# A change to a kernel

A Trainium2 kernel in raw Bass. Each change is traced through the code before it is run; then its result is given, and at the end why.

## The inputs

The reference program's inputs, by name, type and shape:

~~~text
x: float32 [2, 1024, 640]
ctx_768: float32 [2, 2048, 384]
L0_xattn_Wq: float32 [640, 640]
L0_xattn_Wk: float32 [384, 640]
L0_xattn_Wv: float32 [384, 640]
L0_xattn_Wq_ca: float32 [4, 640]
L0_xattn_Wk_ca: float32 [384, 640]
L0_xattn_Wv_ca: float32 [384, 640]
L0_xattn_Wout: float32 [640, 640]
L0_xattn_b_out: float32 [640]
~~~

## The kernel

This version passes the check below. Parts that the changes do not touch are left out, as marked.

~~~python
from contextlib import ExitStack
from dataclasses import dataclass
from typing import Callable
import concourse.bass as bass
from concourse import mybir
import numpy as np
F32 = mybir.dt.float32
F32R = mybir.dt.float32r
ALU = mybir.AluOpType
ACT = mybir.ActivationFunctionType
AX = mybir.AxisListType.X
P = 128
B, SQ, HID = 2, 1024, 640
SKV, CD, NT = 2048, 384, 4
SK = SKV - NT
NH = 8
D = HID // NH
# ... lines 18 to 24 stand in the diff
LASTK = SK - (KT - 1) * P
ST = SQ // P
G = B * NH
DA = D + 1
LO_A = P - D
LO_B = D - LO_A
SHIFT = D + LO_B
RING = 5
MAX_FROM = 6
PB = 4
PF = 3
NA = 3
MXN = ST * SKV // CH
STEPS = MXN + 1
PHASE = 512
FIRST_PIECES = (2, 3, 2, 3, 3, 2, 3, 3, 2, 3, 3, 3)
# ... lines 41 to 47 stand in the diff
    return np.linspace(0, CD - 1, SQ).astype(np.int64)
def token_row(h):
    return 32 * (h % 4) + 16 * (h // 4)
def quarter(h):
    return slice(32 * (h % 4), 32 * (h % 4 + 1))
def products(a, b):
    return ((a[0], b[0]), (a[0], b[1]), (a[1], b[0]))
@dataclass
class Stage:
    sync: Callable
    gpsimd: Callable
    scalar: Callable
    vector: Callable
    tensor: Callable
# ... lines 62 to 64 left out
    def sb(self, name, shape, dt=F32):
        return self.stack.enter_context(self.nc.sbuf_tensor(name, shape, dt))
# ... lines 67 to 78 left out
    def sem(self, name):
        return self.sems.enter_context(self.nc.semaphore(name))
class Heads:
    def __init__(self, s, spare, spare2, b1, eye, mrow):
        sb, sem = s.sb, s.sem
        self.a = [sb(f"a{r}", [P, SKV + SQ], F32R) for r in range(2)]
        self.b = [sb("b0", [P, SKV + SQ], F32R), b1]
# ... lines 86 to 98 left out
        self.o_raw = [spare2[0:DA, 0:SQ], spare[0:DA, 0:SQ]]
        self.den = [None, sb("den1", [P, ST])]
        self.rden = [None, sb("rden1", [P, ST])]
        self.rbc = spare[0:D, SQ:2 * SQ]
# ... lines 103 to 107 left out
        self.s_full, self.e_done, self.ph_done = sem("at_s_full"), sem("at_exp"), sem("at_ph")
# ... lines 109 to 112 left out
    def second(self, s):
        s.align("small_pad")
        self.a.append(s.sb("a2", [P, SKV + SQ], F32R))
# ... lines 116 to 119 left out
    def queries_a(self, g):
        return self.a[g % NA][:, SKV:SKV + SQ]
    def keys_b(self, g):
        return self.b[g % 2][:, 0:SKV]
    def queries_b(self, g):
        return self.b[g % 2][:, SKV:SKV + SQ]
# ... lines 126 to 159 left out
    def score_piece(self, pe, mx_ps, g, k):
        n = g * STEPS + k
        to = mx_ps[n % 2]
# ... lines 163 to 166 left out
        if k < MXN:
            qt, c = divmod(k, SKV // CH)
            w = min(CH, SK - c * CH)
            pe.matmul(to[:, 0:w], self.queries_a(g)[:, qt * P:(qt + 1) * P], self.keys_a(g)[:, c * CH:c * CH + w],
                      start=True, stop=True).then_inc(self.mx_full, 1)
        else:
# ... lines 173 to 175 left out
            pe.matmul(to[0:ST, 0:P], self.mneg[:, g % 2, :], self.eye[:], start=True, stop=True
                      ).then_inc(self.mx_full, 1)
    def max_piece(self, dve, mx_ps, g, k):
        n = g * STEPS + k
        at = mx_ps[n % 2]
        dve.wait_ge(self.mx_full, n + 1)
        if k < MXN:
            qt, c = divmod(k, SKV // CH)
# ... lines 184 to 198 left out
    def spread(self, eng, scratch, g):
# ... lines 200 to 209 left out
        eng.dma_start(self.rbc[:, None, :], scratch["rden"][None, g:g + 1, :].to_broadcast([D, 1, SQ])
# ... lines 211 to 221 left out
def project(nc, outer, kept, w, d, scratch):
    NS = SKV // CH
    NQ = SQ // CH
    with ExitStack() as stack:
        s = Scope(nc, stack, outer.sems)
# ... lines 227 to 242 left out
        ring_out = [outer.sem(f"pj_ring_out{i}") for i in range(RING)]
        v_out = [outer.sem(f"pj_v_out{i}") for i in range(2)]
# ... lines 245 to 255 left out
        n_k = KC * HID
# ... lines 257 to 321 left out
        def sync(sp):
# ... lines 323 to 329 left out
            for b in range(B):
                nr = ns = 0
                for n, (kind, c, m) in enumerate(jobs):
# ... lines 333 to 343 left out
                    if kind in "kq":
                        hi, lo = ring[nr % RING]
                        to = scratch["kh"], scratch["kl"]
                        if kind == "q":
                            to = scratch["qh"], scratch["ql"]
                        at = (bass.ds(b * HID + m * P, P), slice(c * CH, (c + 1) * CH))
                        sp.wait_ge(hi_done, b * NSP + ns + 1)
                        sp.dma_start(to[0][at], hi[:].bitcast(F32)).then_inc(ring_out[nr % RING], 16)
                        sp.wait_ge(done, b * NJ + n + 1 + 8)
                        sp.dma_start(to[1][at], lo[:].bitcast(F32)).then_inc(ring_out[nr % RING], 16)
# ... lines 354 to 356 left out
                    if kind == "v" and m[0] == CH // P - 1:
# ... lines 358 to 362 left out
                        for i, to in enumerate((scratch["vh"], scratch["vl"])):
                            sp.dma_start(to[some, :, at:at + CH // P * DA].rearrange("h p n -> p h n"),
                                         v_t[:, i, u].rearrange("p h t d -> p h (t d)")
                                         ).then_inc(v_out[u], 16)
        def scalar(act):
# ... lines 368 to 371 left out
            def split_ctx(b, c):
                act.wait_ge(ctx_in[c % 2], (b * (NS // 2) + c // 2 + c % 2) * 16)
                act.wait_ge(full, b * NJ + read_ctx(c - 2))
                act.activation(ctx_s[c % 2][0][:], ctx_f[c % 2][:, 0], ACT.Copy).then_inc(ctx_hi, 1)
            def split_x(b, q):
# ... lines 377 to 381 left out
                act.activation(x_s[0][:], x_f[:, 0], ACT.Copy).then_inc(x_hi, 1)
# ... lines 383 to 389 left out
            for k in range(KC):
                act.wait_ge(ctx0_in[k], 16)
                act.activation(ctx_s[0][0][:, k, :], ctx_f[0][:, 0, k, :], ACT.Copy).then_inc(ctx0_hi, 1)
                act.wait_ge(wk_in[k], 16)
                act.activation(w["wk"][0][:, k, :], stages[0][1][:, k, :], ACT.Copy).then_inc(wk_hi, 1)
            def split_w(n):
                name, stage = stages[n]
                act.wait_ge(w_in[n], 16)
                act.activation(w[name][0][:], stage, ACT.Copy).then_inc(w_hi, 1)
# ... lines 399 to 401 left out
            for b in range(B):
                nr = 0
                for n, (kind, c, m) in enumerate(jobs):
# ... lines 405 to 423 left out
                    if kind == "v":
# ... lines 425 to 430 left out
                        act.activation(v_pair[0][:, u, :, t, 0:D],
                                       banks[n % 8][:, 0:HALF].rearrange("p (h d) -> p h d", d=D), ACT.Copy
                                       ).then_inc(hi_done, 1)
                    elif kind == "u":
                        if b == 0 and c == 0:
                            act.wait_ge(marks_in, 16)
                        dst = u_all[:, bass.ds(b * SQ + c * CH, CH)]
                        act.activation(dst, banks[n % 8][:], ACT.Identity, bias=marks[:, 2:3], scale=marks[:, 0:1]
                                       ).then_inc(hi_done, 1)
                    else:
                        act.wait_ge(ring_out[nr % RING], (b * (NR // RING) + nr // RING + 1) * 32)
                        act.activation(ring[nr % RING][0][:], banks[n % 8][:], ACT.Copy).then_inc(hi_done, 1)
                        nr += 1
        def vector(dve):
            def split_ctx(b, c):
                dve.wait_ge(ctx_hi, b * NS + c)
                hi, lo = ctx_s[c % 2]
                dve.tensor_tensor(lo[:], ctx_f[c % 2][:, 0], hi[:].bitcast(F32), ALU.subtract).then_inc(ctx_lo, 1)
            def split_x(b, q):
                dve.wait_ge(x_hi, b * NQ + q + 1)
                hi, lo = x_s
                dve.tensor_tensor(lo[:], x_f[:, 0], hi[:].bitcast(F32), ALU.subtract).then_inc(x_lo, 1)
# ... lines 453 to 462 left out
            for k in range(KC):
                hi, lo = ctx_s[0]
                dve.wait_ge(ctx0_hi, k + 1)
                dve.tensor_tensor(lo[:, k, :], ctx_f[0][:, 0, k, :], hi[:, k, :].bitcast(F32),
                                  ALU.subtract).then_inc(ctx0_lo, 1)
                hi, lo = w["wk"]
                dve.wait_ge(wk_hi, k + 1)
                dve.tensor_tensor(lo[:, k, :], stages[0][1][:, k, :], hi[:, k, :].bitcast(F32),
                                  ALU.subtract).then_inc(wk_lo, 1)
            def split_w(n):
                name, stage = stages[n]
                dve.wait_ge(w_hi, n)
                dve.tensor_tensor(w[name][1][:], stage, w[name][0][:].bitcast(F32),
                                  ALU.subtract).then_inc(w_lo, 1)
# ... lines 477 to 479 left out
            for b in range(B):
                nr = ns = 0
                for n, (kind, c, m) in enumerate(jobs):
# ... lines 483 to 505 left out
                    if kind == "v":
                        t, u = m
                        at = (slice(None), u, slice(None), t, slice(0, D))
                        dve.tensor_tensor(v_pair[1][at], bank[:, 0:HALF].rearrange("p (h d) -> p h d", d=D),
                                          v_pair[0][at].bitcast(F32), ALU.subtract).then_inc(done, 1)
                    elif kind == "u":
                        if b == 0 and c == 0:
                            dve.wait_ge(marks_in, 16)
                        dst = u_all[:, bass.ds(b * SQ + c * CH, CH)]
                        dve.scalar_tensor_tensor(out=dst, in0=bank[:], scalar=marks[:, 1:2], in1=dst.bitcast(F32),
                                                 op0=ALU.mult, op1=ALU.add).then_inc(done, 1)
                    else:
                        hi, lo = ring[nr % RING]
                        dve.tensor_tensor(lo[:], bank[:], hi[:].bitcast(F32), ALU.subtract).then_inc(done, 1)
                        nr += 1
                    ns += 1
        def tensor(pe):
            def first_keys():
                for k in range(KC):
                    for i, (a, y) in enumerate(products(w["wk"], ctx_s[0])):
# ... lines 526 to 532 left out
                        for m in range(MC):
                            mm = pe.matmul(banks[m][:], a[:, k, m * P:(m + 1) * P], y[:, k, :],
                                           start=k == 0 and i == 0, stop=k == KC - 1 and i == 2)
                            if k == KC - 1 and i == 2:
                                mm.then_inc(full, 1)
            pe.sem_inc(done, 8)
            pe.sem_inc(full, NJ)
            for b in range(B):
                for n, (kind, c, m) in enumerate(jobs):
# ... lines 542 to 553 left out
                    if kind == "m":
# ... lines 555 to 559 left out
                        pe.matmul(bank[:], ca[quarter(h), at:at + (P - 1) * KC + 1:KC],
                                  u_all[quarter(h), bass.ds(b * SQ + u * CH, CH)], start=True, stop=True
# ... lines 562 to 564 left out
                    mm = None
                    for k in range(nk):
                        if kind == "k":
                            pairs = [(a[:, k, m * P:(m + 1) * P], y[:, k, :])
                                     for a, y in products(w["wk"], ctx_s[c % 2])]
                            to = bank[:]
                        elif kind == "v":
                            t, u = m
                            pairs = [(a[:, k, t * P:(t + 1) * P], y[:, k, u * HALF:(u + 1) * HALF])
                                     for a, y in products(ctx_s[c % 2], w["wv"])]
                            to = bank[:, 0:HALF]
                        elif kind == "q":
                            pairs = [(a[:, k, m * P:(m + 1) * P], y[:, k, :]) for a, y in products(w["wq"], x_s)]
                            to = bank[:]
                        else:
                            pairs = [(a[:, k, :], y[:, k, :]) for a, y in products(w["wqca"], x_s)]
                            to = bank[:]
                        for i, (a, y) in enumerate(pairs):
                            mm = pe.matmul(to, a, y, start=k == 0 and i == 0, stop=k == nk - 1 and i == 2)
                    mm.then_inc(full, 1)
        def written(eng):
# ... lines 586 to 590 left out
        def evicted(pe, left):
            pe.wait_ge(done, B * NJ + 8 - left)
        return Stage(sync, gpsimd, scalar, vector, tensor), written, evicted
def spread_tokens(act, kept, to, b, h):
    at = (b * 2 + h // 4) * CD
    return act.activation(to[:, h * CD:(h + 1) * CD], kept["ca"][:, at:at + CD].bitcast(F32), ACT.Copy,
                          scale=kept["marks"][:, 5 + h % 4:6 + h % 4])
def shift_tokens(eng, kept, ca, b):
    for h in range(NH):
        r = token_row(h) + 3 * NT
# ... lines 601 to 603 left out
def tokens(nc, outer, kept, at, written, evicted, d, scratch):
    with ExitStack() as stack:
        s = Scope(nc, stack, outer.sems)
        wqT = kept["wqT"]
        wout = wqT
        wkca, wvca, caT, mask = kept["wkca"], kept["wvca"], kept["caT"], kept["mask"]
        s.align("heads_pad")
        ca = [s.sb("ca0", [P, NH * CD], F32R), kept["ca1"]]
        xn = [s.sb("xn0", [P, ST, NH, DA]), kept["xn1"]]
        s.align("xn0_pad")
        onehot_f = kept["ca_f"][:, 0:SQ]
# ... lines 615 to 622 stand in the diff
        s2 = s.sb("s2", [P, B, KC, HT])
        t2 = s.sb("t2", [P, B, KC * NH])
        r2 = s.sb("r2", [P, B, KC * NH])
        f_ps = [s.psum(f"f_ps{i}", [P, CH]) for i in range(2)]
        s_ps = [s.psum(f"s_ps{i}", [P, 2, CH]) for i in range(2)]
        acc_t = [s.psum(f"acc_t_ps{i}", [P, CH]) for i in range(2)]
        acc_ps = [a[0:DA, 0:CD] for a in acc_t]
        t_ps = [a[:, CD:CD + KC * (HT + 2)].rearrange("p (c n) -> p c n", c=KC) for a in acc_t]
        wqT_in, wout_in = kept["wqT_in"], s.sem("tk_wout_in")
        tok_full, tok_done, bd_done = s.sem("tk_tok_full"), s.sem("tk_tok"), s.sem("tk_bd")
        wk2_in, wk2_full, wk2_done = s.sem("tk_wk2_in"), s.sem("tk_wk2_full"), s.sem("tk_wk2")
        vw_full, vw_hi, vw_done = s.sem("tk_vw_full"), s.sem("tk_vw_hi"), s.sem("tk_vw")
        ca0_done = s.sem("tk_ca0")
        pairs = ST // 2
        xn_in = [[s.sem(f"tk_xn_in{j}") for j in range(pairs)], kept["xn1_in"]]
        oh_in, oh_done, eye_in = s.sem("tk_onehot_in"), s.sem("tk_onehot"), s.sem("tk_eye_in")
        ntop_in = kept["ntop_in"]
# ... lines 640 to 645 stand in the diff
        spans = []
        for c in range(KC):
            q = np.flatnonzero(idx // P == c)
            lo, hi = int(q[0]), int(q[-1]) + 1
            cuts = [lo, CH, hi] if lo < CH < hi else [lo, hi]
            spans += [(c, a, z) for a, z in zip(cuts, cuts[1:])]
        order = (1, 0)
        heads = [(b, h) for b in order for h in range(NH)]
        rows = lambda a: a.rearrange("(m p) n -> p m n", p=P)
        def maxima(k):
            k -= MAX_FROM * pairs
# ... lines 657 to 659 left out
        def sync(sp):
            xv = d["x_ones"].rearrange("b (t p) (h d) -> b p t h d", p=P, d=DA)
            def values(b):
                for t in range(ST):
                    sp.dma_start(xn[b][:, t], xv[b, :, t]).then_inc(xn_in[b][t // 2], 16)
            written(sp)
# ... lines 666 to 668 left out
            sp.dma_start(wout[:], rows(d["wout"])).then_inc(wout_in, 16)
            at.load_a(sp, scratch, 0)
            values(0)
            sp.wait_ge(kept["ca_lo"], 1)
            sp.dma_start(onehot_f, d["onehot"]).then_inc(oh_in, 16)
            sp.wait_ge(at.kb_ones, 1)
            at.load_b(sp, scratch, 0)
            at.load_v(sp, scratch, 0)
            at.load_a(sp, scratch, 1)
            sp.wait_ge(ca0_done, NH)
            shift_tokens(sp, kept, ca[0], 0)
# ... lines 680 to 685 stand in the diff
            pool.wait_ge(at.one_done, 1)
            pool.wait_ge(eye_in, 16)
            pool.tensor_tensor(at.eye[:], eye_f[:], at.one[:].to_broadcast([P, P]), ALU.mult).then_inc(at.eye_done, 1)
            pool.wait_ge(oh_in, 16)
            pool.tensor_tensor(onehot[:], onehot_f, at.one[:].to_broadcast([P, SQ]), ALU.mult).then_inc(oh_done, 1)
        def scalar(act):
            def raw_out(n):
                act.wait_ge(pv_done, (n + 1) * pairs)
                if n >= 2:
                    act.wait_ge(t_full, n - 1)
                act.activation(raw[n % 2][:], acc_ps[n % 2], ACT.Copy).then_inc(raw_done, 1)
            def exp2(i):
# ... lines 698 to 713 stand in the diff
                    act.wait_ge(s_full, k + 1)
                    if k >= 3:
                        act.wait_ge(pv_done, k - 2)
                    act.activation(p1[k % 3][:], s_ps[k % 2][:, :, 0:CD], ACT.Exp,
                                   scale=SCALE).then_inc(e_done, 1)
                    if j == 1 and n:
                        raw_out(n - 1)
                    if n in (2, 3):
                        spread_tokens(act, kept, ca[0], 0, (n - 2) * pairs + j).then_inc(ca0_done, 1)
                if n == NH:
# ... lines 724 to 735 stand in the diff
                steps[0] += 1
                ins.then_inc(step, 1)
                dve.wait_ge(step, steps[0])
            def fold(n):
                b, h = heads[n]
                dve.wait_ge(t_full, n + 1)
                chained(dve.reciprocal(rden[:, n % 2, :], t_ps[n % 2][:, :, HT]))
                for c in range(KC):
                    r = rden[:, n % 2, c:c + 1]
                    if h == 0:
                        chained(dve.tensor_scalar(s2[:, b, c, :], t_ps[n % 2][:, c, 0:HT], r, None, ALU.mult))
                    else:
                        chained(dve.scalar_tensor_tensor(out=s2[:, b, c, :], in0=t_ps[n % 2][:, c, 0:HT], scalar=r,
                                                         in1=s2[:, b, c, :], op0=ALU.mult, op1=ALU.add))
            def center(b):
                v = s2[:, b].rearrange("p c (h t) -> p (c h) t", t=NT)
                chained(dve.tensor_reduce(t2[:, b, :], v, AX, ALU.max))
                dve.tensor_tensor(v, v, t2[:, b, :, None].to_broadcast([P, KC * NH, NT]),
                                  ALU.subtract).then_inc(d2_done, 1)
            def weigh(i, b):
                v = s2[:, b].rearrange("p c (h t) -> p (c h) t", t=NT)
                dve.wait_ge(e2_done, i + 1)
                chained(dve.tensor_reduce(t2[:, b, :], v, AX, ALU.add))
                chained(dve.reciprocal(r2[:, b, :], t2[:, b, :]))
                by = r2[:, b, :].rearrange("p (c h) -> p c h", c=KC)[:, :, :, None].to_broadcast([P, KC, NH, NT])
# ... lines 761 to 774 stand in the diff
                                ).then_inc(tok_done, 1)
            dve.wait_ge(kept["small_in"], 64)
            dve.wait_ge(tok_done, 2)
            for i in range(2):
# ... lines 779 to 785 stand in the diff
            for b in range(B):
                dve.tensor_copy(kept["wk2"][0:D, b, :, 0:HT],
                                f_ps[0][0:D, :].rearrange("p (h b n) -> p b h n", h=NH, b=B)[:, b]
                                ).then_inc(wk2_done, 1)
            for k in range(len(heads) * pairs):
                n, j = divmod(k, pairs)
                for m in maxima(k):
                    at.max_piece(dve, f_ps, 0, m)
                    if m == MXN - 1:
                        at.top(dve, 0)
                if n and j == 2:
                    fold(n - 1)
                    if n == NH:
                        center(order[0])
                    if n == NH + 1:
                        weigh(0, order[0])
# ... lines 802 to 811 stand in the diff
                    pe.wait_ge(kept["small_in"], 64)
                i, m = divmod(group, MC)
                wt = (wkca, wvca)[i]
                for c in range(KC):
                    mm = pe.matmul(f_ps[i][:, m * B * NT:(m + 1) * B * NT], wt[:, c, m * P:(m + 1) * P],
                                   caT[:, c, :], start=c == 0, stop=c == KC - 1)
                if m == MC - 1:
# ... lines 819 to 846 stand in the diff
            def scores(k):
                n, j = divmod(k, pairs)
                b, h = heads[n]
                if j == 0:
                    pe.wait_ge(ntop_in[b][h], 16)
                if k < 2:
                    evicted(pe, 4 - 2 * k)
                else:
                    pe.wait_ge(e_done, k - 1)
                for t in range(2):
                    st = 2 * j + t
                    mm = pe.matmul(s_ps[k % 2][:, t, 0:CD],
                                   kept["u"][:, b * SQ + st * P:b * SQ + (st + 1) * P],
                                   ca[b][:, h * CD:(h + 1) * CD], start=True, stop=True)
                mm.then_inc(s_full, 1)
            def token_scores(n):
                b, h = heads[n]
# ... lines 864 to 866 left out
                for c in range(KC):
                    mm = pe.matmul(t_ps[n % 2][:, c, :], raw[n % 2][:, c * P:(c + 1) * P],
                                   kept["wk2"][:, b, h, :], start=True, stop=True)
                mm.then_inc(t_full, 1)
            total = len(heads) * pairs
            scores(0)
            for k in range(total):
                n, j = divmod(k, pairs)
                b, h = heads[n]
                if k + 1 < total:
                    scores(k + 1)
                if n == 0 or (b == 0 and h == 0):
                    pe.wait_ge(xn_in[b][j], 32)
                pe.wait_ge(e_done, k + 1)
                if k == 0:
                    evicted(pe, 0)
# ... lines 883 to 885 left out
                for t in range(2):
                    mm = pe.matmul(acc_ps[n % 2], xn[b][:, 2 * j + t, h, :], p1[k % 3][:, t, :],
                                   start=j == 0 and t == 0, stop=j == pairs - 1 and t == 1)
                mm.then_inc(pv_done, 1)
                for m in maxima(k):
                    if m == 0:
                        pe.wait_ge(wk2_done, B)
                    at.score_piece(pe, f_ps, 0, m)
                for group in FOLD_AT.get(k, ()):
                    fold_tokens(group)
                if k == 5:
                    fold_keys()
                if j == 2 and n:
# ... lines 899 to 916 stand in the diff
    g, t = divmod(n + EARLY, KT)
# ... lines 918 to 925 stand in the diff
        v_s, o_raw = at.v_s, at.o_raw
        wout_f = kept["ca_f"][:].rearrange("p (m n) -> p m n", m=MC)
        prob = kept["probs"]
        s.align("v1_pad")
        prob_hi = s.sb("prob_hi", [P, PB, SQ], F32R)
        prob_lo = s.sb("prob_lo", [P, PB, SQ], F32R)
# ... lines 932 to 938 stand in the diff
        s_full, e_done, ph_done, pv_done = at.s_full, at.e_done, at.ph_done, at.pv_done
        pl_dve, pl_pool = s.sem("at_pl_dve"), s.sem("at_pl_pool")
        wout_in, wout_hi, wout_lo = s.sem("at_wout_in"), s.sem("at_wout_hi"), s.sem("at_wout_lo")
        N = G * KT
        keys = lambda n: P if n % KT < KT - 1 else LASTK
        on_pool = [n % KT in POOL_T and n < N - KT for n in range(N)]
        def wait_low(eng, n):
# ... lines 946 to 949 left out
        def make_low(eng, n, sem):
            r = keys(n)
            eng.wait_ge(e_done, n + 1)
            eng.tensor_tensor(pl[n % PB][0:r, :], prob[n % PF][0:r, :], ph[n % PB][0:r, :].bitcast(F32),
                              ALU.subtract).then_inc(sem, 1)
        def sync(sp, prefetch):
            gathered(sp, B)
# ... lines 957 to 960 left out
            sp.dma_start(wout_f, d["wout"].rearrange("(m p) n -> p m n", p=P)).then_inc(wout_in, 16)
# ... lines 962 to 977 left out
        def gpsimd(pool):
            def split_wout(k):
                m, low = divmod(k, 2)
                hi, lo = wout
                if low:
                    pool.wait_ge(wout_hi, m + 1)
                    pool.tensor_tensor(lo[:, m, :], wout_f[:, m, :], hi[:, m, :].bitcast(F32),
                                       ALU.subtract).then_inc(wout_lo, 1)
                else:
                    pool.wait_ge(wout_in, 16)
                    pool.tensor_tensor(hi[:, m, :], wout_f[:, m, :], at.one[:].to_broadcast([P, HID]),
                                       ALU.mult).then_inc(wout_hi, 1)
            gathered(pool, B)
            at.fill_ones(pool, 1)
            pool.wait_ge(at.kb_ones, 2)
            for n in range(N):
                g, t = divmod(n, KT)
# ... lines 995 to 1001 left out
        def scalar(act):
            def exp(n, between=lambda: None):
# ... lines 1004 to 1007 left out
                act.activation(ph[n % PB][0:r, :], s_ps[n % 2][0:r, :], ACT.Exp, scale=SCALE
                               ).then_inc(ph_done, 1)
                between()
                if n >= PF:
                    wait_low(act, n - PF)
                act.activation(prob[n % PF][0:r, :], s_ps[n % 2][0:r, :], ACT.Exp, scale=SCALE
                               ).then_inc(e_done, 1)
            def take(g):
                act.wait_ge(pv_done, (g + 1) * KT)
                if g >= 2:
# ... lines 1018 to 1023 stand in the diff
                between = (lambda: take(g)) if t == KT - 1 else (lambda: None)
                if n + 2 < N:
                    exp(n + 2, between)
                else:
                    between()
        def vector(dve, early_split):
            def split(n):
# ... lines 1031 to 1033 left out
            for n in range(N):
                g, t = divmod(n, KT)
# ... lines 1036 to 1048 left out
        def tensor(pe):
            def scores(n, between):
                g, t = divmod(n, KT)
                r = keys(n)
                if t == 0:
                    at.a_loaded(pe, g)
                    pe.wait_ge(at.qkb_in[g % 2], (g // 2 + 1) * 64)
                    pe.wait_ge(at.neg_in[g % 2], (g // 2 + 1) * 16)
                if n >= 2:
                    pe.wait_ge(e_done, n - 1)
                for a, y, first in ((at.keys_a(g), at.queries_a(g), True), (at.keys_b(g), at.queries_b(g), False)):
                    rows = P if first else SHIFT + 1
                    for u in range(2):
                        mm = pe.matmul(s_ps[n % 2][0:r, u * CH:(u + 1) * CH], a[0:rows, t * P:t * P + r],
                                       y[0:rows, u * CH:(u + 1) * CH], start=first, stop=not first)
                    if first:
                        between()
                mm.then_inc(s_full, 1)
            def values(n, between):
                g, t = divmod(n, KT)
                r = keys(n)
                if t == 0:
                    pe.wait_ge(at.v_in[g % 2], (g // 2 + 1) * 32)
                    if g:
                        pe.wait_ge(at.o_act, g)
                pe.wait_ge(ph_done, n + 1)
                hi, lo = v_s[g % 2][:, 0], v_s[g % 2][:, 1]
                for m, (a, y) in enumerate(((hi, ph), (lo, ph), (hi, pl))):
                    if y is pl:
                        wait_low(pe, n)
                    for u in range(2):
                        mm = pe.matmul(o_ps[:, u * CH:(u + 1) * CH], a[0:r, t, :],
                                       y[n % PB][0:r, u * CH:(u + 1) * CH],
                                       start=t == 0 and m == 0, stop=t == KT - 1 and m == 2)
                    if m < 2:
# ... lines 1084 to 1094 stand in the diff
                    piece = todo.pop(0) if todo else None
# ... lines 1096 to 1106 stand in the diff
def output(nc, outer, kept, at, wout, d, scratch, out):
    with ExitStack() as stack:
        s = Scope(nc, stack, outer.sems)
        bias = kept["u_flat"][:, 0:HID]
        x_t = [kept["u_flat"][:, (1 + i) * HID:(2 + i) * HID] for i in range(2)]
        o_t = [a[:, 0:HID] for a in kept["probs"]]
        NO, NU, TU, NT_OUT = len(o_t), B * SQ // CH, CH // P, B * ST
        unit = lambda a: a[:, 0:MC * CH].rearrange("p (m n) -> p m n", m=MC)
        values = lambda p: at.v_s[p][:].rearrange("p i t d -> p (i t d)")
        whole = [unit(a) for a in (at.a[1], at.b[0], at.a[0], values(1))]
        high = [unit(a) for a in (at.a[2], values(0), at.b[1], at.prob_hi[:].rearrange("p i n -> p (i n)"))]
        hs_v = scratch["hs"].rearrange("(b m p) q -> b p m q", m=MC, p=P)
        halves = SQ // CH
        N, LAST = G * KT, NT_OUT - 1
# ... lines 1121 to 1126 left out
        def load_unit(sp, i):
            b, q = divmod(i, halves)
            sp.dma_start(whole[i].bitcast(F32), hs_v[b, :, :, q * CH:(q + 1) * CH]).then_inc(hs_in[i], 16)
        def load_x(eng, n):
            b, t = divmod(n, ST)
            eng.dma_start(x_t[n % 2], d["x"][b, t * P:(t + 1) * P, :]).then_inc(x_in[n % 2], 16)
        def prefetch(sp, i):
# ... lines 1134 to 1137 left out
            if i == 0:
                sp.dma_start(bias, d["bias"].to_broadcast([P, HID])).then_inc(bias_in, 16)
# ... lines 1140 to 1145 left out
        def low_part(dve, i, m):
            dve.wait_ge(hi[i], m + 1)
            dve.tensor_tensor(whole[i][:, m], whole[i][:, m].bitcast(F32), high[i][:, m].bitcast(F32),
                              ALU.subtract).then_inc(lo[i], 1)
        def early_split(dve, t):
# ... lines 1151 to 1155 left out
            if t >= first:
                i, m = divmod(t - first, MC)
# ... lines 1158 to 1179 left out
        def scalar(act):
            for n in range(NT_OUT):
                act.wait_ge(done, n + 1)
                rows, cols = slice(n * P, (n + 1) * P), slice(0, HALF if n == LAST else HID)
                act.dma_start(out[rows, cols], o_t[n % NO][:, cols]).then_inc(o_out[n % NO], 16)
# ... lines 1185 to 1187 left out
                if i:
# ... lines 1189 to 1191 left out
                    act.activation(high[i], whole[i].bitcast(F32), ACT.Copy).then_inc(hi[i], MC)
            act.wait_ge(done, NT_OUT + 1)
            act.dma_start(out[LAST * P:(LAST + 1) * P, HALF:HID], o_t[LAST % NO][:, HALF:HID]
# ... lines 1195 to 1197 left out
        def vector(dve):
            at.invert(dve, G - 1)
            for n in range(NT_OUT):
# ... lines 1201 to 1205 left out
                ps = at.wide[SLOTS[n % 4]]
                if n < LAST:
                    dve.tensor_tensor(u(o_t[n % NO]), ps[:, :, 0:HALF], u(x_t[n % 2]), ALU.add).then_inc(done, 1)
                else:
                    dve.tensor_tensor(o_t[n % NO][:, 0:HALF], ps[:, 0, 0:HALF], x_t[n % 2][:, 0:HALF], ALU.add
                                      ).then_inc(done, 1)
                    dve.wait_ge(full, n + 2)
                    dve.tensor_tensor(o_t[n % NO][:, HALF:HID], ps[:, 1, 0:HALF], x_t[n % 2][:, HALF:HID], ALU.add
# ... lines 1214 to 1218 left out
        def tensor(pe):
            for n in range(NT_OUT):
                i, t = divmod(n, TU)
                b, q = divmod(n, ST)
                ps = at.wide[SLOTS[n % 4]]
                if n == 0:
                    pe.wait_ge(at.mx_done, G * STEPS)
                elif n < 3:
                    pe.wait_ge(at.e_done, N - 2 + n)
# ... lines 1228 to 1234 left out
                tokens_of = slice(t * P, (t + 1) * P)
                for us in ((0, 1),) if n < LAST else ((0,), (1,)):
                    for m in range(MC):
                        for k, (a, y) in enumerate(products((high[i], whole[i]), wout)):
                            for u in us:
                                pe.matmul(ps[:, u, 0:HALF], a[:, m, tokens_of], y[:, m, u * HALF:(u + 1) * HALF],
                                          start=m == 0 and k == 0, stop=False)
                    for u in us:
                        mm = pe.matmul(ps[:, u, 0:HALF], kept["p2g"][:, b, q * P:(q + 1) * P],
                                       kept["vw"][:, b, u * HALF:(u + 1) * HALF], start=False, stop=True)
                    mm.then_inc(full, 1)
        return Stage(sync, gpsimd, scalar, vector, tensor), prefetch, early_split
def program(nc, d, out):
    dram = lambda name, shape: nc.dram_tensor(name, shape, F32, kind="Internal").ap()
    scratch = {
        "kh": dram("k_hi_d", [B * HID, SKV]), "kl": dram("k_lo_d", [B * HID, SKV]),
        "qh": dram("q_hi_d", [B * HID, SQ]), "ql": dram("q_lo_d", [B * HID, SQ]),
        "vh": dram("v_hi_d", [G, P, KT * DA]), "vl": dram("v_lo_d", [G, P, KT * DA]), "hs": dram("heads_d", [B * HID, SQ]), "rden": dram("rden_d", [G, SQ]),
    }
    with ExitStack() as stack:
# ... lines 1255 to 1257 left out
        u = s.place_before("u", [P, B * SQ], F32R)
        u_flat = s.sb("u_place", [P, B * SQ])
        ca_raw, ca = s.place_row(("ca_raw", [P, B * 2 * CD], F32), ("ca", [P, B * 2 * CD], F32R))
        ca_f = s.sb("ca_f", [P, MC * HID])
        n_x, n_k, n_p = ST * NH * DA, KC * HID, 2 * CD
        n_c, n_m = KC * B * NT, MC * NH
        _, eye = s.place_row(("x_f_used", [P, n_k + n_c + n_m + CD], F32), ("eye", [P, P], F32R))
        x_f = s.sb("x_f", [P, 1, MC, CH])
        kept = {
            "u": u, "u_flat": u_flat, "ca_f": ca_f, "ca_raw": ca_raw, "ca": ca,
            "marks": marks, "ntop": ntop,
            "ca_in": s.sem("ca_in"), "ca_lo": s.sem("ca_lo"),
            "x_f": x_f,
            "small_in": s.sem("small_in"),
# ... lines 1272 to 1274 left out
        wq_store = s.place_before("wq_store", [P, 2, MC, HID], F32R)
        wq_flat = s.sb("wq_place", [P, 2 * MC * HID])
        kept["ca1"] = s.place_before("ca1", [P, NH * CD], F32R)
        probs = s.sb("probs", [P, PF, SQ])
        assert PF * SQ == NH * CD
# ... lines 1280 to 1289 left out
        kept["wqT"] = s.place_before("wqT", [P, MC, HID])
        b1 = s.place_before("b1", [P, SKV + SQ], F32R)
        s.sb("wqT_place", [P, MC * HID])
# ... lines 1293 to 1298 left out
        with ExitStack() as inner:
            ws = Scope(nc, inner, stack)
            pair = lambda n, k, c: (ws.sb(f"{n}_hi", [P, k, c], F32R), ws.sb(f"{n}_lo", [P, k, c], F32R))
            ring = [(ws.sb(f"out_hi{i}", [P, CH], F32R), ws.sb(f"out_lo{i}", [P, CH], F32R)) for i in range(RING)]
            v_t = ws.sb("v_t", [P, 2, 2, NH // 2, CH // P, DA])
            ws.align("v_t_pad")
            w = {"ring": ring, "v_t": v_t, "wq": (wq_store[:, 0], wq_store[:, 1]), "wk": pair("wk", KC, HID),
                 "wv": pair("wv", KC, HID), "wqca": (ws.sb("wqca_hi", [P, MC, P], F32R), wqca_lo)}
# ... lines 1307 to 1319 stand in the diff
            def _(sp):
                projecting.sync(sp)
                asking.sync(sp)
                attending.sync(sp, prefetch)
                ending.sync(sp)
            @block.gpsimd
            def _(pool):
                projecting.gpsimd(pool)
                asking.gpsimd(pool)
                attending.gpsimd(pool)
                ending.gpsimd(pool)
            @block.scalar
            def _(act):
                projecting.scalar(act)
                asking.scalar(act)
                attending.scalar(act)
                ending.scalar(act)
            @block.vector
            def _(dve):
                projecting.vector(dve)
                asking.vector(dve)
                attending.vector(dve, early_split)
                ending.vector(dve)
            @block.tensor
            def _(pe):
                projecting.tensor(pe)
                asking.tensor(pe)
                attending.tensor(pe)
                ending.tensor(pe)
def layouts(x, ctx, Wq, Wk, Wv, Wq_ca, Wk_ca, Wv_ca, Wout, b_out):
# ... lines 1350 to 1354 left out
    for h in range(NH):
        r = token_row(h)
        for i in range(3):
            wqca[h, :, r + i * NT:r + (i + 1) * NT] = Wq_ca[:, h * D:(h + 1) * D].T
            ca_rows[:, r + i * NT:r + (i + 1) * NT, h // 4, :] = ca
        low_u, low_ca = slice(r + 2 * NT, r + 3 * NT), slice(r + NT, r + 2 * NT)
        marks[low_u, 0], marks[low_u, 1], marks[r + 3 * NT, 2] = -1, 1, 1
# ... lines 1362 to 1366 left out
    frame = np.zeros((DA, B, NH, HT + 2), np.float32)
    frame[D, :, :, HT] = 1
    x_ones = np.ones((B, SQ, NH, DA), x.dtype)
    x_ones[:, :, :, 0:D] = x.reshape(B, SQ, NH, D)
    onehot = np.zeros((P, SQ), np.float32)
    onehot[gather_index() % P, np.arange(SQ)] = 1
    return {
        "x": x, "x_ones": x_ones.reshape(B, SQ, NH * DA), "xT": x.transpose(0, 2, 1), "ctxT": ctx.transpose(0, 2, 1),
        "wq": Wq, "wqT": Wq.T, "wk": Wk, "wv": Wv, "wkca": Wk_ca, "wvca": Wv_ca, "wout": Wout,
        "bias": b_out.reshape(1, HID), "caT": ca.transpose(2, 0, 1).reshape(CD, B * NT),
        "wqca": wqca.reshape(HID, P), "ca_rows": ca_rows.reshape(B, P, 2 * CD), "marks": marks,
        "mask": mask.reshape(HID, NH), "wk2_frame": frame, "onehot": onehot, "eye": np.eye(P, dtype=np.float32),
    }
def kernel(x, ctx_768, L0_xattn_Wq, L0_xattn_Wk, L0_xattn_Wv, L0_xattn_Wq_ca, L0_xattn_Wk_ca,
# ... lines 1381 to 1390 left out
    out = nc.dram_tensor("out", (B, SQ, HID), F32, kind="ExternalOutput").ap()
# ... lines 1392 to 1394 left out
~~~

## The check

Each version is built for the chip and then run in the instruction-level simulator with its race detector on. The run must end, and the outputs must be finite and agree with the reference within bounds. A version can fail by a data race, a semaphore race, a deadlock, NaN or inf, wrong values, a read of memory that it has not written, or a refusal by the build. The simulator fills memory that was never written with NaN and refuses most reads of bytes that still belong to an earlier tile.

## Change 1, to the kernel above

~~~diff
--- before.py
+++ after.py
@@ -18,7 +18,6 @@
 SCALE = float(D) ** -0.5
 MC, KC = HID // P, CD // P
 HT = NH * NT
-K3 = 3 * HT
 CH = 512
 HALF = HID // 2
 KT = SKV // P
@@ -41,7 +40,7 @@
 EARLY = 4
 POOL_T = (4, 9, 14)
 SPLIT_AT = 1
-SLOTS = (1, 0, 2, 3)
+SLOTS = (1, 2, 0, 3)
 FOLD_AT = {0: (0, 1, 2), 1: (3, 4, 5), 2: (6, 7), 3: (8, 9)}
 GROUPS_AT = {("q", 1): (0, 1, 2, 3, 4), ("k", 2): (0, 2, 4), ("v", 2): (1, 4, 7), ("k", 3): (1,)}
 def gather_index():
@@ -615,8 +614,8 @@
         onehot = s.sb("onehot", [P, SQ], F32R)
         p1 = [kept["p1_0"]] + [s.sb(f"p1_{i}", [P, 2, CD]) for i in (1, 2)]
         eye_f = s.sb("eye_f", [P, P])
-        p2 = s.sb("p2", [P, B, KC, 3, NH, NT], F32R)
-        bd = [s.sb("bd0", [P, MC, B, NH, NT]), s.sb("bd1", [P, MC, B, 3, NH, NT])]
+        p2 = s.sb("p2", [P, B, KC, 4, NH, NT], F32R)
+        bd = [s.sb("bd0", [P, MC, B, NH, NT]), s.sb("bd1", [P, MC, 2, B, NH, NT])]
         tok = [s.sb(f"tok{i}", [P, MC, B * NT]) for i in range(2)]
         raw = kept["raw"]
         rden = s.sb("tk_rden", [P, 2, KC])
@@ -640,6 +639,7 @@
         s_full, e_done, pv_done = s.sem("tk_s_full"), s.sem("tk_exp"), s.sem("tk_pv")
         raw_done, t_full = s.sem("tk_raw"), s.sem("tk_t_full")
         step = s.sem("tk_step")
+        p2_zero = s.sem("tk_p2_zero")
         d2_done, e2_done, p2_done = s.sem("tk_d2"), s.sem("tk_e2"), s.sem("tk_p2")
         g_full, g_done = s.sem("tk_g_full"), s.sem("tk_g_done")
         idx = gather_index()
@@ -680,6 +680,9 @@
             at.shift(sp, 0)
         def gpsimd(pool):
             written(pool)
+            for b in range(B):
+                pool.memset(p2[:, b, :, 3 * (1 - b)].bitcast(F32), 0.0).then_inc(p2_zero, 1)
+                pool.wait_ge(p2_zero, b + 1)
             at.fill_ones(pool, 0)
             pool.wait_ge(at.kb_ones, 1)
             pool.memset(at.one[:], 1.0).then_inc(at.one_done, 1)
@@ -698,16 +701,16 @@
                 b = order[i]
                 act.wait_ge(d2_done, i + 1)
                 act.activation(s2[:, b], s2[:, b], ACT.Exp, scale=SCALE).then_inc(e2_done, 1)
-            def vw_out(k):
-                b, u = divmod(k, 2)
-                act.wait_ge(vw_full, k + 1)
-                act.activation(kept["vw"][:, b, u * HALF:(u + 1) * HALF], f_ps[u][0:K3, 0:HALF],
-                               ACT.Copy).then_inc(vw_hi, 1)
-            def copy_gathered(i):
-                b = order[i]
-                act.wait_ge(g_full, i + 1)
-                act.activation(kept["p2g"][:, b, :], s_ps[b][0:K3].rearrange("p u n -> p (u n)"),
-                               ACT.Copy).then_inc(g_done, 1)
+            def vw_out(u):
+                act.wait_ge(vw_full, u + 1)
+                for b in range(B):
+                    act.activation(kept["vw"][:, b, u * HALF:(u + 1) * HALF], f_ps[u][:, 0:HALF], ACT.Copy
+                                   ).then_inc(vw_hi, 1)
+            def first_copy():
+                b = order[0]
+                act.wait_ge(g_full, 1)
+                act.activation(kept["p2g"][:, b, :], s_ps[b][:].rearrange("p u n -> p (u n)"), ACT.Copy
+                               ).then_inc(g_done, 1)
             for n, (b, h) in enumerate(heads):
                 for j in range(pairs):
                     k = n * pairs + j
@@ -724,12 +727,14 @@
                     exp2(0)
             raw_out(len(heads) - 1)
             vw_out(0)
-            copy_gathered(0)
+            first_copy()
+            exp2(1)
             vw_out(1)
-            exp2(1)
-            vw_out(2)
-            vw_out(3)
-            copy_gathered(1)
+        def last_copy(act):
+            b = order[-1]
+            act.wait_ge(g_full, B)
+            act.activation(kept["p2g"][:, b, :], s_ps[b][:].rearrange("p u n -> p (u n)"), ACT.Copy
+                           ).then_inc(g_done, 1)
         def vector(dve):
             steps = [0]
             def chained(ins):
@@ -761,14 +766,15 @@
                 w = s2[:, b].rearrange("p c (h t) -> p c h t", t=NT)
                 chained(dve.tensor_tensor(w, w, by, ALU.mult))
                 for r in range(2):
-                    chained(dve.tensor_copy(p2[:, b, :, r], w))
-                dve.tensor_tensor(p2[:, b, :, 2], w, p2[:, b, :, 0].bitcast(F32), ALU.subtract).then_inc(p2_done, 1)
-            def low_vw(k):
-                b, u = divmod(k, 2)
-                dve.wait_ge(vw_hi, k + 1)
-                to = kept["vw"][HT:2 * HT, b, u * HALF:(u + 1) * HALF]
-                dve.tensor_tensor(to, f_ps[u][HT:2 * HT, 0:HALF], to.bitcast(F32),
-                                  ALU.subtract).then_inc(vw_done, 1)
+                    chained(dve.tensor_copy(p2[:, b, :, b + r], w))
+                dve.tensor_tensor(p2[:, b, :, b + 2], w, p2[:, b, :, b].bitcast(F32), ALU.subtract).then_inc(p2_done, 1)
+            def low_vw(u):
+                cols = slice(u * HALF, (u + 1) * HALF)
+                dve.wait_ge(vw_hi, B * (u + 1))
+                for b in range(B):
+                    own, low = slice(b * HT, (b + 1) * HT), slice((b + 1) * HT, (b + 2) * HT)
+                    dve.tensor_tensor(kept["vw"][low, b, cols], f_ps[u][own, 0:HALF],
+                                      kept["vw"][own, b, cols].bitcast(F32), ALU.subtract).then_inc(vw_done, 1)
             for i in range(2):
                 dve.wait_ge(tok_full, i + 1)
                 dve.tensor_copy(tok[i][:], f_ps[i][:, 0:MC * B * NT].rearrange("p (m t) -> p m t", m=MC)
@@ -779,7 +785,7 @@
                 for b in range(B):
                     t = tok[i][:, :, None, b * NT:(b + 1) * NT].to_broadcast([P, MC, NH, NT])
                     own = mask[:, :, :, None].to_broadcast([P, MC, NH, NT])
-                    for to in [bd[0][:, :, b]] if i == 0 else [bd[1][:, :, b, r] for r in range(3)]:
+                    for to in [bd[0][:, :, b]] if i == 0 else [bd[1][:, :, r, b] for r in range(2)]:
                         dve.tensor_tensor(to, t, own, ALU.mult).then_inc(bd_done, 1)
             dve.wait_ge(wk2_full, 1)
             dve.wait_ge(wk2_in, 16)
@@ -802,10 +808,8 @@
             low_vw(0)
             fold(len(heads) - 1)
             center(order[1])
+            weigh(1, order[1])
             low_vw(1)
-            weigh(1, order[1])
-            low_vw(2)
-            low_vw(3)
         def tensor(pe):
             def fold_tokens(group):
                 if group == 0:
@@ -819,28 +823,28 @@
                     mm.then_inc(tok_full, 1)
             def fold_keys():
                 pe.wait_ge(wqT_in, 16)
-                pe.wait_ge(bd_done, 4 * B)
+                pe.wait_ge(bd_done, 3 * B)
                 for h in range(NH):
                     for m in range(MC):
                         mm = pe.matmul(f_ps[0][0:D, h * B * HT:(h + 1) * B * HT], wqT[:, m, h * D:(h + 1) * D],
                                        bd[0][:, m].rearrange("p b h t -> p (b h t)"),
                                        start=m == 0, stop=m == MC - 1)
                 mm.then_inc(wk2_full, 1)
-            def fold_values(b, u):
+            def fold_values(u):
                 pe.wait_ge(wout_in, 16)
-                if b:
-                    pe.wait_ge(vw_done, u + 1)
+                pe.wait_ge(bd_done, 3 * B)
                 for m in range(MC):
-                    own = bd[1][:, m, b].rearrange("p r h t -> p (r h t)")
-                    mm = pe.matmul(f_ps[u][0:K3, 0:HALF], own,
-                                   wout[:, m, u * HALF:(u + 1) * HALF], start=m == 0, stop=m == MC - 1)
+                    own = bd[1][:, m].rearrange("p r b h t -> p (r b h t)")
+                    mm = pe.matmul(f_ps[u][:, 0:HALF], own, wout[:, m, u * HALF:(u + 1) * HALF],
+                                   start=m == 0, stop=m == MC - 1)
                 mm.then_inc(vw_full, 1)
-            def gather(i):
-                b = order[i]
-                pe.wait_ge(p2_done, i + 1)
-                pe.wait_ge(e_done, total - 1 + (b == (total - 1) % 2))
+            def first_gather():
+                b = order[0]
+                pe.wait_ge(p2_zero, 2)
+                pe.wait_ge(p2_done, 1)
+                pe.wait_ge(e_done, total)
                 for c, a, z in spans:
-                    mm = pe.matmul(s_ps[b][0:K3, a // CH, a % CH:a % CH + z - a],
+                    mm = pe.matmul(s_ps[b][:, a // CH, a % CH:a % CH + z - a],
                                    p2[:, b, c].rearrange("p r h t -> p (r h t)"),
                                    onehot[:, a:z], start=True, stop=True)
                 mm.then_inc(g_full, 1)
@@ -899,18 +903,24 @@
                     token_scores(n - 1)
             pe.wait_ge(oh_done, 1)
             pe.wait_ge(at.mx_done, STEPS)
-            fold_values(0, 0)
+            fold_values(0)
             token_scores(len(heads) - 1)
-            gather(0)
-            fold_values(0, 1)
-            fold_values(1, 0)
-            fold_values(1, 1)
-            gather(1)
+            first_gather()
+            fold_values(1)
+        def last_gather(pe):
+            b = order[-1]
+            pe.wait_ge(p2_done, B)
+            pe.wait_ge(e_done, len(heads) * pairs)
+            for c, a, z in spans:
+                mm = pe.matmul(s_ps[b][:, a // CH, a % CH:a % CH + z - a],
+                               p2[:, b, c].rearrange("p r h t -> p (r h t)"),
+                               onehot[:, a:z], start=True, stop=True)
+            mm.then_inc(g_full, 1)
         def folded_values(pe):
             pe.wait_ge(vw_done, 2 * B)
         def gathered(eng, n):
             eng.wait_ge(g_done, n)
-        return Stage(sync, gpsimd, scalar, vector, tensor), folded_values, gathered
+        return Stage(sync, gpsimd, scalar, vector, tensor), (folded_values, gathered, last_gather, last_copy)
 def pieces(n):
     if n < KT - EARLY:
         return [(1, k) for k in range(sum(FIRST_PIECES[:n]), sum(FIRST_PIECES[:n + 1]))]
@@ -918,8 +928,9 @@
     each = MXN // KT
     rows = [None, (g, MXN)] if t == 0 and g < G else []
     return rows + ([(g + 1, each * t + k) for k in range(each)] if g + 1 < G else [])
-def attend(nc, outer, kept, at, wout, folded_values, gathered, d, scratch):
+def attend(nc, outer, kept, at, wout, tokens_end, d, scratch):
     assert sum(FIRST_PIECES) == MXN and len(FIRST_PIECES) == KT - EARLY
+    folded_values, gathered, last_gather, last_copy = tokens_end
     with ExitStack() as stack:
         s = Scope(nc, stack, outer.sems)
         at.second(s)
@@ -932,7 +943,7 @@
         at.prob_hi = prob_hi
         ph, pl = [prob_hi[:, i] for i in range(PB)], [prob_lo[:, i] for i in range(PB)]
         wide = [s.psum(f"at_ps{i}", [P, 2, CH]) for i in range(4)]
-        s_ps = [wide[i][:].rearrange("p u n -> p (u n)") for i in (0, 2)]
+        s_ps = [wide[i][:].rearrange("p u n -> p (u n)") for i in (2, 0)]
         mx_ps = [wide[1][:, i] for i in range(2)]
         o_ps = wide[3][0:DA].rearrange("p u n -> p (u n)")
         at.wide = wide
@@ -1018,6 +1029,7 @@
                     act.wait_ge(at.hs_out[g % 2], 16 * (g // 2))
                 act.activation(o_raw[g % 2][:], o_ps, ACT.Copy).then_inc(at.o_act, 1)
             exp(0)
+            last_copy(act)
             exp(1)
             for n in range(N):
                 g, t = divmod(n, KT)
@@ -1084,11 +1096,11 @@
                         between()
                 mm.then_inc(pv_done, 1)
             pe.wait_ge(at.kb_ones, 1)
+            gathered(pe, 1)
+            scores(0, lambda: None)
+            last_gather(pe)
             folded_values(pe)
-            scores(0, lambda: None)
-            gathered(pe, 1)
             scores(1, lambda: None)
-            gathered(pe, B)
             for n in range(N):
                 todo = pieces(n)
                 def between():
@@ -1096,11 +1108,12 @@
                     if piece:
                         at.score_piece(pe, mx_ps, *piece)
                 if n == 0:
-                    between()
-                    between()
+                    values(n, lambda: None)
+                    gathered(pe, B)
                 if n + 2 < N:
                     scores(n + 2, between)
-                values(n, between)
+                if n:
+                    values(n, between)
                 while todo:
                     between()
         return Stage(sync, gpsimd, scalar, vector, tensor)
@@ -1307,13 +1320,13 @@
             projecting, written, evicted = project(nc, s, kept, w, d, scratch)
         kept |= {
             "wk2": s.sb("wk2", [DA, B, NH, HT + 2]), "wk2_pad": s.align("wk2_pad"),
-            "vw": s.sb("vw", [K3, B, HID], F32R),
-            "p2g": s.sb("p2g", [K3, B, SQ], F32R),
+            "vw": s.sb("vw", [P, B, HID], F32R),
+            "p2g": s.sb("p2g", [P, B, SQ], F32R),
         }
         at = Heads(s, x_flat, x_hi_flat, b1, eye, mrow)
-        asking, folded_values, gathered = tokens(nc, s, kept, at, written, evicted, d, scratch)
+        asking, tokens_end = tokens(nc, s, kept, at, written, evicted, d, scratch)
         wout = w["wq"]
-        attending = attend(nc, s, kept, at, wout, folded_values, gathered, d, scratch)
+        attending = attend(nc, s, kept, at, wout, tokens_end, d, scratch)
         ending, prefetch, early_split = output(nc, s, kept, at, wout, d, scratch, out.rearrange("b s n -> (b s) n"))
         with nc.Block() as block:
             @block.sync
~~~

### Trace

**Step 1. The hunks in order.**
- Constants: `K3` goes. `SLOTS` becomes (1, 2, 0, 3).
- `p2` has 4 row blocks instead of 3. `bd[1]` becomes [MC, 2, B, NH, NT].
- New semaphore `p2_zero`, with two Pool memsets of `p2`.
- ACT: `vw_out(u)` copies 128 rows for both b. `first_copy` stays in tokens and `last_copy` moves to attend.
- DVE: `weigh` writes blocks b, b+1 and b+2. `low_vw(u)` shifts by one quadrant. `bd` is written with 2 repeats.
- The tail becomes low_vw(0), fold, center, weigh, low_vw(1).
- PE: `bd_done` target 3*B, `fold_values(u)`, `first_gather`, `last_gather`.
- attend: `s_ps` = wide[2], wide[0]. The start order changes, and `values(0)` precedes the score pieces.
- `vw` and `p2g` take 128 partitions.

**Step 2. Does the 128-row algebra hold?** `bd[1][:, m]` flattens as (r b h t), 2*2*32 = 128 columns, so `f_ps[u]` rows are V0, V1, V0, V1. ACT copies all of them into `vw[:, b]`.
For b=0, `own` is 0:32 and `low` is 32:64, giving hi0, lo0, hi0, hi1. `p2[:, 0]` blocks are hi, hi, lo, 0, so the products are hi·hi, hi·lo, lo·hi and 0·hi1.
For b=1, `own` is 32:64 and `low` is 64:96, giving hi0, hi1, lo1, hi1. The `p2[:, 1]` blocks are 0, hi, hi, lo. The sum is again right. Every row is written and finite, so 0 times hi stays 0.

**Step 3. Who writes the zero blocks?** `3 * (1 - b)` is block 3 for b=0 and block 0 for b=1, exactly the ones `weigh` leaves. The low block reads `p2[:, b, :, b]`, written by `chained` r=0. Pool reaches `p2_zero` 2, and `pe.wait_ge(p2_zero, 2)` stands before both gathers in PE program order.
The memset writes through `.bitcast(F32)` into a tile that a F32R matmul reads. GpSimd may write SBUF, and 0 is exact. Whether the builder insists on a F32R producer is not shown; `fill_ones`, run on Pool before `one` exists, is left out. The memset follows `written(pool)`, whose body is also left out, though `sp` relies on the same call before filling new tiles.

**Step 4. Is the shifted `low_vw` legal and ordered?** It has one PSUM input and one SBUF input, both starting at partition 32b, and output at 32(b+1). These are quadrant starts. The Trainium skill's VectorE model tracks input and output start quadrants separately, so they may differ. There is only one PSUM tensor input.
`vw_hi` needs B*(u+1), 2 then 4, so both ACT copies from `f_ps[u]` are complete before DVE reads the bank and overwrites rows of `vw`. For b=1 it reads `vw[32:64, 1]`, which the b=0 instruction does not touch.

**Step 5. Counts.** `bd_done`: i=0 gives 2, i=1 gives 4, total 6 = 3*B. `vw_done`: 2 per u, total 4 = 2*B. `vw_full` reaches 1 and 2, `g_full` 1 and 2, and `g_done` 1 and 2. The removed `vw_done` wait guarded reuse of `f_ps[u]` by b=1; each bank now gets one fold, so nothing is reused.

**Step 6. Can the tokens tail lock?** PE: fold(0), token_scores(15), gather, fold(1). ACT: raw_out(15), vw_out(0), first_copy, exp2(1), vw_out(1). DVE: low_vw(0) needs vw_out(0); fold(15) needs token_scores(15); center lets exp2(1) run; weigh follows; low_vw(1) needs `vw_hi` 4. `first_gather` needs `p2_done` 1, made during n = NH+1. Every edge points backwards.

**Step 7. PSUM overlays at the boundary.** In allocation order f_ps holds banks 0-1, s_ps0 2-3, s_ps1 4-5, acc 6-7; wide[0..3] are the same pairs.
- `scores(0)` goes to wide[2] = old s_ps1. `gathered(pe, 1)` says `first_copy` has left it.
- `last_gather` writes banks 2-3, after `e_done` 64.
- `scores(1)` goes to banks 0-1, after `vw_done` 4, hence after all readers of f_ps.
- `values(0)` goes to 6-7. `p2_done` 2 comes after fold(15) on DVE, and `raw_done` is waited in hidden lines of `token_scores`.
- Score pieces use mx_ps, banks 2-3, only after `gathered(pe, B)`.

**Step 8. SBUF overlays, since exp(0) now runs before the last gather.** Does `ph[0]` cover `onehot` or `p2`? In floats per partition: tokens has ca0 0-3072, xn0 3072-8256, onehot 8256-9280, p1 to 10816, eye_f to 10944, p2 10944-11712. attend has a2 0-3072, a v1 of 2*16*81 = 2592 to 5664, prob_hi 5664-9760, prob_lo after it. Pads and lines 116-119 are not visible, so this is an estimate.
`ph[0]` is 5664-6688, inside xn0, whose last PE read precedes `scores(0)`. MATMULs complete in program order, so `s_full` 1 covers it. `ph[2]` touches onehot, but exp(2) follows exp(1), which needs `scores(1)`, issued after `last_gather`. `pl[0]` lies on p1, already consumed; `pl[1]` touches p2 and needs `e_done` 2, again after `last_gather`. `prob[0]` lies on ca1, read only by the b=1 heads.

**Step 9. ACT and PE at attend's start.** exp(0) needs `scores(0)`; `last_copy` needs `last_gather`, which needs weigh(1), whose e2 was done in tokens. exp(1) needs `scores(1)`, which needs `vw_done` 4. The order is free of cycles. Pool and SP still start at `gathered(…, B)`, so overwriting wqT through b1 comes after `fold_values(1)`.

**Step 10. `values(0)` before pieces (1, 0) and (1, 1).** It ends in `wait_low(pe, 0)`, and block 0 is not on Pool (`POOL_T` is 4, 9, 14), so DVE must make low(0). Does DVE first wait at `mx_full` for piece 0? If so, PE and DVE wait on each other, because both pieces now follow `values(0)`. The DVE loop body, lines 1036 to 1048, is left out, and where `SPLIT_AT = 1` places which split is not shown. If DVE splits block 0 before its first max piece, the order is sound. This stays open.

**Step 11. Output.** `e_done` N-1 frees s_ps[(N-2)%2] = s_ps[0] = wide[2] = SLOTS[1]; `e_done` N frees wide[0] = SLOTS[2]. `p2g` and `vw` contract over 128 rows, all written. Space: p2 +192 floats, bd1 -320, net shrinkage.

**Step 12. Weighing.** The printed lines yield no fault. The riskiest new access is `ph[0]` and `scores(0)` running beside the last gather; `gathered(pe, 1)` and PE order close it. The residual risks are the unseen place of the first DVE split (a hang) and a possible F32R producer rule for the memset. The forecast is a pass.

Verdict before the run: it passes the check (chance of passing: 72 in 100).

### Result

The version passed the check. It also gave the right result on a Trainium2 chip.

## Why change 1 passed

A near version failed with a data race:

~~~text
PsumBankConflict: PSUM bank conflict (core 0): DVE READ(f_ps0) and the earlier Activation READ(f_ps0) both use PSUM bank 0, partitions 0-31, and nothing orders them: the earlier instruction is Activation instruction #251 and engine DVE is only synchronized with Activation instructions through #250.
Prior Instruction I-1689 : ACT Activation out=[dt.float32r@vw_set+640:[[1280, 128], [1, 320]]] in=[dt.float32@f_ps0_set:[[512, 128], [1, 320]], 0, 1, 0] func=ActivationFunctionType.Copy  update:S[tk_vw_hi]++1
[cut]
~~~

From that version to this one:

~~~diff
--- before.py
+++ after.py
@@ -771,7 +771,7 @@
             def low_vw(u):
                 cols = slice(u * HALF, (u + 1) * HALF)
+                dve.wait_ge(vw_hi, B * (u + 1))
                 for b in range(B):
                     own, low = slice(b * HT, (b + 1) * HT), slice((b + 1) * HT, (b + 2) * HT)
-                    dve.wait_ge(vw_hi, B * u + b + 1)
                     dve.tensor_tensor(kept["vw"][low, b, cols], f_ps[u][own, 0:HALF],
                                       kept["vw"][own, b, cols].bitcast(F32), ALU.subtract).then_inc(vw_done, 1)
~~~

The version holds, and the easiest place to break it is PSUM bank 0 in the folded values. `vw_out(u)` now issues two ScalarE copies from `f_ps[u]`, one per b, each with `.then_inc(vw_hi, 1)`. `low_vw(u)` reads the same bank on VectorE. Its wait `dve.wait_ge(vw_hi, B * (u + 1))` stands before the b loop and asks for 2 at u=0 and 4 at u=1, so both copies are complete before either subtraction reads.

The near version waited for `B * u + b + 1` inside the loop, which is 1 at u=0, b=0. That orders the read after the first copy alone. The message matches: ACT #251 writes `vw_set+640`, the b=1 copy at u=0, and VectorE is synchronized only through #250. The VectorE read of partitions 0-31 is likely the b=0 subtraction, since `own` is then 0:32.

The data dependence was met, because `vw[own, 0]` was ready. What was missing is the order between two reads of one bank. The Trainium skill's page on PSUM gives the rule: two engines on the same bank and quadrant at once collide, reads against reads included. The message enforces the same rule.

The trace in hindsight. Step 4 decided it: `vw_hi` "2 then 4, so both ACT copies from `f_ps[u]` are complete before DVE reads the bank". That is the real protection, although step 12 ranked the early `ph[0]` and `scores(0)` as the riskiest access.



The pass settles step 10's possible hang, which rested on the left-out VectorE loop, and step 3's doubts about the memset seen through `.bitcast(F32)` and the hidden body of `written`. Step 7 leaned on left-out lines for `raw_done`, and step 8's overlay was an estimate with unseen pads; the run found no fault in either, without confirming the addresses.

To carry over. When one engine's copy out of a PSUM bank becomes several, check that another engine reading the same bank and quadrant waits for the last copy, not just for the one whose data it uses.
